# A change to a kernel

A Trainium2 kernel in raw Bass. Each change is traced through the code before it is run; then its result is given, and at the end why.

## The inputs

The reference program's inputs, by name, type and shape:

~~~text
r_dense_features: float32 [2048, 128]
ids: int32 [2048, 26]
tbl_0: float32 [1250, 128]
tbl_1: float32 [1000, 128]
tbl_2: float32 [1250, 128]
tbl_3: float32 [12500, 128]
tbl_4: float32 [12500, 128]
tbl_5: float32 [12500, 128]
tbl_6: float32 [12500, 128]
tbl_7: float32 [1250, 128]
tbl_8: float32 [12500, 128]
tbl_9: float32 [12500, 128]
tbl_10: float32 [1000, 128]
tbl_11: float32 [125000, 128]
tbl_12: float32 [1250, 128]
tbl_13: float32 [1000, 128]
tbl_14: float32 [1000, 128]
tbl_15: float32 [1000, 128]
tbl_16: float32 [1250, 128]
tbl_17: float32 [12500, 128]
tbl_18: float32 [1250, 128]
tbl_19: float32 [1250, 128]
tbl_20: float32 [1250, 128]
tbl_21: float32 [12500, 128]
tbl_22: float32 [1000, 128]
tbl_23: float32 [1250, 128]
tbl_24: float32 [1250, 128]
tbl_25: float32 [1250, 128]
W_top1: float32 [607, 512]
b_top1: float32 [512]
W_top2: float32 [512, 256]
b_top2: float32 [256]
W_top3: float32 [256, 1]
~~~

## The kernel

This version passes the check below. Parts that the changes do not touch are left out, as marked.

~~~python
from contextlib import ExitStack
import numpy as np
import concourse.bass as bass
from concourse import mybir
F32 = mybir.dt.float32
F32R = mybir.dt.float32r
I32 = mybir.dt.int32
ALU = mybir.AluOpType
ACT = mybir.ActivationFunctionType
P = 128
FEATURES = 26
VECTORS = FEATURES + 1
DIM = 128
BATCH = 2048
TILES = BATCH // P
TILES_PER_UNIT = 2
UNITS = TILES // TILES_PER_UNIT
UNIT = TILES_PER_UNIT * P
ONE_HOT = [1, 10, 13, 14, 15, 22, 0]
GATHERED = [f for f in range(FEATURES) if f not in ONE_HOT]
ONE_HOT_TABLES = len(ONE_HOT)
ORDER = [0] + [f + 1 for f in GATHERED] + [f + 1 for f in ONE_HOT]
TRANSPOSED = 1 + len(GATHERED)
PER_BANK = 4
BANKFULS = TRANSPOSED // PER_BANK
SLOT = 32
SAMPLES_PER_GROUP = P // SLOT
GROUPS = P // SAMPLES_PER_GROUP
UNIT_GROUPS = TILES_PER_UNIT * GROUPS
BATCH_GROUPS = 8
BATCHES = GROUPS // BATCH_GROUPS
ROW_STEP = VECTORS + 1
PAIR_J = VECTORS - 1
PAIR_K = (VECTORS - 1) // 2
PAIRS = VECTORS * (VECTORS - 1) // 2
PAIR_CHUNKS = 3
PAIR_ROWS = PAIRS // PAIR_CHUNKS
J_PER_CHUNK = PAIR_ROWS // PAIR_K
HIDDEN1 = 512
HIDDEN2 = 256
H1_CHUNKS = HIDDEN1 // P
H2_CHUNKS = HIDDEN2 // P
ONE_HOT_RING = 12
PREFILL = 8
BEFORE_SCORES = 10
# ... lines 46 to 68 left out
def dlrm_tower(nc, dense, ids, one_hot_ids, tables, w1, w2, mlp_columns, out):
# ... lines 70 to 80 left out
    w1_pairs = w1[2 * DIM :, :].rearrange("(c r) o -> r c o", r=PAIR_ROWS)
    products = nc.dram_tensor("products_scratch", [VECTORS * VECTORS, UNIT], F32).ap()
# ... lines 83 to 86 left out
    with ctx:
        def sb(name, shape, dt=F32):
            return ctx.enter_context(nc.sbuf_tensor(name, shape, dt))
        def pb(name, shape, dt=F32):
            return ctx.enter_context(nc.psum_tensor(name, shape, dt))
        def sem(name):
            return ctx.enter_context(nc.semaphore(name))
# ... lines 94 to 97 left out
        E = sb("E", [P, 2, TILES_PER_UNIT, P * SLOT])
# ... lines 99 to 106 left out
        dense_t = sb("dense_t", [P, 2, SAMPLES_PER_GROUP, TILES_PER_UNIT, GROUPS])
        pairs_t = sb("pairs_t", [P, PAIR_CHUNKS, UNIT])
        pairs_hi = sb("pairs_hi", [P, PAIR_CHUNKS, UNIT], F32R)
        pairs_lo = sb("pairs_lo", [P, PAIR_CHUNKS, UNIT], F32R)
        w1_dense = sb("w1_dense", [P, HIDDEN1])
        w1_pair_hi = sb("w1_pair_hi", [P, PAIR_CHUNKS, HIDDEN1], F32R)
        w1_pair_lo = sb("w1_pair_lo", [P, PAIR_CHUNKS, HIDDEN1], F32R)
# ... lines 114 to 118 left out
        b1_sb = columns[:, :H1_CHUNKS]
        b2_sb = columns[:, H1_CHUNKS : H1_CHUNKS + H2_CHUNKS]
        w3_sb = columns[:, H1_CHUNKS + H2_CHUNKS :]
        h1 = sb("h1", [P, H1_CHUNKS, UNIT])
        w1_dense_parts = h1[:].rearrange("p c x -> p (c x)").rearrange("p (h o) -> p h o", h=2)
        h2 = sb("h2", [P, H2_CHUNKS, TILES_PER_UNIT, P])
        scores = sb("scores", [P, TILES_PER_UNIT, P])
# ... lines 126 to 129 left out
        acc = [pb(f"acc{b}", [P, 2 * UNIT]) for b in range(2)]
# ... lines 131 to 147 left out
        mlp_done = sem("mlp_done")
        ones_ready = sem("ones_ready")
        partial_scores_done = sem("partial_scores_done")
        scores_done = sem("scores_done")
        acc_read = sem("acc_read")
        dots_done = [sem(f"dots_done{b}") for b in range(2)]
        dots_read = [sem(f"dots_read{b}") for b in range(2)]
        prods_stored = sem("prods_stored")
        pairs_landed = sem("pairs_landed")
        last_stored = sem("last_stored")
        last_landed = sem("last_landed")
        weights_landed = sem("weights_landed")
        w1_hi_done = sem("w1_hi_done")
        w1_ready = sem("w1_ready")
        pairs_hi_done = sem("pairs_hi_done")
        pairs_ready = sem("pairs_ready")
        out_stored = sem("out_stored")
        WEIGHT_LOADS = 4
        HIDDEN = H1_CHUNKS + H2_CHUNKS
        ACC_MLP = HIDDEN + 1
        PER_UNIT = ONE_HOT_TABLES + ACC_MLP
        assert PER_UNIT % 2 == 0
        def is_unit(u, which):
            return isinstance(u, int) and u == which
        def uses_before(u):
            return (u - 1) * PER_UNIT + (ONE_HOT_TABLES + len(early))
        def lookup_use(u, k):
            if is_unit(u, 0):
                return k
            if is_unit(u, 1) and k in early:
                return ONE_HOT_TABLES + k
            if k in late:
                return uses_before(u) + (k - late.start)
            return uses_before(u - 1) + (len(late) + k + HIDDEN * (k >= 1) + (k >= 2))
        def mlp_use(u):
            if is_unit(u, UNITS - 1):
                return mlp_use(u - 1) + ACC_MLP
            return uses_before(u + 1) + (len(late) + (0 if is_unit(u, UNITS - 2) else 1))
        def any_unit(u):
            return u if isinstance(u, int) else 3
        def lookup_bank(u, k):
            return acc[lookup_use(any_unit(u), k) % 2]
        def mlp_bank(u, i):
            return acc[(mlp_use(any_unit(u)) + i) % 2]
        def scores_bank(u):
            return mlp_bank(u, HIDDEN + (0 if is_unit(u, UNITS - 2) else 1))
        READS = BATCHES * TILES_PER_UNIT // 2
        def e_out(q, j, n0, n):
            v = E[:, q, j, :].rearrange("p (g s n) -> p n s g", n=SLOT, s=SAMPLES_PER_GROUP)
            return v[:, n0 : n0 + n, :, :]
        def last_bank(j, i):
            return acc[(mlp_use(UNITS - 1) + j * ACC_MLP + i) % 2]
        def ahead(engine, count):
            if not isinstance(count, int):
                engine.compute_val(count)
            return count
        def wait(engine, semaphore, count):
            if not (isinstance(count, int) and count == 0):
                engine.wait_ge(semaphore, count)
        def all_units(engine, unit):
            unit(0, 0)
            with engine.Fori(0, UNITS // 2 - 1) as pair:
                for q in (1, 0):
                    unit(pair * 2 + (2 - q), q)
            unit(UNITS - 1, 1)
        block = ctx.enter_context(nc.Block())
        def load_pairs(engine, part, cols, landed):
            if part < PAIR_CHUNKS:
                j0 = part * J_PER_CHUNK
                j1 = min(j0 + J_PER_CHUNK, PAIR_J)
                dst = pairs_t[0 : (j1 - j0) * PAIR_K, part, cols]
                src = products_diag[j0:j1, 1 : PAIR_K + 1, cols]
            else:
                main = (PAIR_J - (PAIR_CHUNKS - 1) * J_PER_CHUNK) * PAIR_K
                dst = pairs_t[main:PAIR_ROWS, PAIR_CHUNKS - 1, cols]
                src = products_diag[0 : PAIR_ROWS - main, PAIR_K + 1, cols]
            engine.dma_start(dst, src).then_inc(landed, 16)
        def store_tile(engine, j, s, stored):
            engine.dma_start(
                products_store_tile[:, :, j, s, :],
                prods[s * SLOT : s * SLOT + VECTORS, :, j * GROUPS : (j + 1) * GROUPS],
            ).then_inc(stored, 16)
        def pairs_hi_out(engine, mlps, cols):
            if mlps_landed := (UNITS * 64 + 32 if is_unit(mlps, UNITS) else None):
                engine.wait_ge(pairs_landed, mlps_landed)
                engine.wait_ge(last_landed, 32)
            else:
                engine.wait_ge(pairs_landed, (mlps + 1) * 64)
            nc.scalar.copy(pairs_hi[:PAIR_ROWS, :, cols], pairs_t[:PAIR_ROWS, :, cols]).then_inc(pairs_hi_done, 1)
        def pairs_lo_out(engine, mlps, cols):
            engine.wait_ge(pairs_hi_done, mlps + 1)
            nc.vector.tensor_tensor(
                pairs_lo[:PAIR_ROWS, :, cols], pairs_t[:PAIR_ROWS, :, cols],
                pairs_hi[:PAIR_ROWS, :, cols].bitcast(F32), ALU.subtract,
            ).then_inc(pairs_ready, 1)
        def move_last_tile(engine, first, stored, landed):
            for b in range(2):
                engine.wait_ge(dots_read[b], UNITS * READS)
            engine.wait_ge(pairs_landed, UNITS * 64)
            for s in range(first, SAMPLES_PER_GROUP, 2):
                store_tile(engine, 1, s, stored)
            engine.wait_ge(prods_stored, UNITS * 64 + 32)
            engine.wait_ge(last_stored, 32)
            engine.wait_ge(acc_read, mlp_use(UNITS - 2) + H1_CHUNKS)
            for part in range(first, PAIR_CHUNKS + 1, 2):
                load_pairs(engine, part, slice(P, UNIT), landed)
        @block.gpsimd
        def _(pool):
            nc.gpsimd.memset(identity[:], 0.0).then_inc(identity_blank, 1)
            for kind, chunks in enumerate(chunk_kinds):
                nc.gpsimd.iota(
                    row_number_i[:, kind, :chunks], pattern=[[1, chunks]], base=0, channel_multiplier=chunks
                ).then_inc(iota_done, 1)
            pool.wait_ge(identity_blank, 1)
            nc.gpsimd.affine_select(
                out=identity[:], in_=identity[:], compare_op=ALU.not_equal, fill=1.0, base=0,
                pattern=[[-1, P]], channel_multiplier=1,
            ).then_inc(identity_ready, 1)
            pool.wait_ge(ids_landed, 16)
            def unit(u, q):
                nc.gpsimd.tensor_copy(
                    idx[:, q, :], ids_all[:, bass.ds(u * (TILES_PER_UNIT * FEATURES), TILES_PER_UNIT * FEATURES)]
                ).then_inc(idx_ready, 1)
                idx_count = ahead(pool, u + 1)
                for j in range(TILES_PER_UNIT):
                    for i, f in enumerate(GATHERED):
                        n = i + 1
                        if n == 1 or n % PER_BANK == 0:
                            pool.wait_ge(ids_landed, 16)
                            if j == 0 and n == 1:
                                pool.wait_ge(idx_ready, idx_count)
                            wait(pool, turned_done[j][n // PER_BANK], u)
                        col = j * FEATURES + f
                        pool.indirect_dma_start(
                            out=rows[:, j, n, :], out_offset=None, in_=tables[f],
                            in_offset=bass.IndirectOffsetOnAxis(ap=idx[:, q, col : col + 1], axis=0),
                        ).then_inc(rows_landed[j][n // PER_BANK], 16)
            all_units(pool, unit)
            move_last_tile(pool, 1, last_stored, last_landed)
        @block.sync
        def _(sp):
            sp.dma_start(ids_all[:], ids_v).then_inc(ids_landed, 16)
            def load_spread(u, part):
                if not is_unit(u, 0):
                    made_count = ahead(sp, u * total_chunks if part else (u - 1) * total_chunks + early_chunks)
# ... lines 293 to 295 left out
                sp.dma_start(
                    ids_spread[part][:].rearrange("p k x -> p (k x)"),
                    one_hot_ids[bass.ds(u, 1), first * UNIT : (first + tables_here) * UNIT].partition_broadcast(P),
                ).then_inc(spread_landed[part], 16)
            def load_dense(u):
                if not (is_unit(u, 0)):
# ... lines 302 to 329 left out
            def unit(u, q):
                if not (is_unit(u, UNITS - 1)):
                    load_spread(u + 1, 1)
                    load_dense(u + 1)
                    load_spread(u + 2, 0)
                if is_unit(u, UNITS - 1):
                    return last_unit()
                dots_count = ahead(sp, (u + 1) * READS)
                pairs_count = ahead(sp, u * 64)
                for b in range(2):
                    sp.wait_ge(dots_read[b], dots_count)
                wait(sp, pairs_landed, pairs_count)
                for s in range(SAMPLES_PER_GROUP):
                    sp.dma_start(
                        products_store[:, :, s, :], prods[s * SLOT : s * SLOT + VECTORS, :, :]
                    ).then_inc(prods_stored, 16)
                free_count = mlp_use(u - 1) + H1_CHUNKS if not (is_unit(u, 0)) else 0
                free_count = ahead(sp, free_count)
                sp.wait_ge(prods_stored, (u + 1) * 64)
                wait(sp, acc_read, free_count)
                for part in range(PAIR_CHUNKS + 1):
                    load_pairs(sp, part, slice(0, UNIT), pairs_landed)
            def last_unit():
                u = UNITS - 1
                for b in range(2):
                    sp.wait_ge(dots_read[b], u * READS + READS // 2)
                sp.wait_ge(pairs_landed, u * 64)
                for s in range(SAMPLES_PER_GROUP):
                    store_tile(sp, 0, s, prods_stored)
                sp.wait_ge(prods_stored, (u + 1) * 64)
                sp.wait_ge(acc_read, mlp_use(u - 1) + H1_CHUNKS)
                for part in range(PAIR_CHUNKS + 1):
                    load_pairs(sp, part, slice(0, P), pairs_landed)
                move_last_tile(sp, 0, prods_stored, pairs_landed)
            all_units(sp, unit)
            sp.wait_ge(acc_read, mlp_use(UNITS - 1) + TILES_PER_UNIT * ACC_MLP)
            sp.dma_start(out_v, y[:]).then_inc(out_stored, 16)
            sp.wait_ge(out_stored, 16)
        def tile_steps(u, j):
            if j == 0:
                if is_unit(u, 0):
                    return
                lookups = [(u, k) for k in late]
                if not is_unit(u, UNITS - 1):
                    lookups.append((u + 1, 0))
                after_bankful = {0: 1, 2: 1, 3: 1, 4: len(lookups) - 3}
            else:
                if is_unit(u, UNITS - 1):
                    return
                lookups = [(u + 1, k) for k in early[0 if is_unit(u, 0) else 1 :]]
                after_bankful = {1: 1, 3: 1, 4: len(lookups) - 2}
            for g in range(BANKFULS):
                yield "turn", g
                for _ in range(after_bankful.get(g, 0)):
                    yield "look up", lookups.pop(0)
                if g == 1 and j == 1 and not is_unit(u, 0):
                    yield "scores", None
        def batch_quadrants(j, batch, b):
            g0 = j * GROUPS + batch * BATCH_GROUPS
            for s in range(SAMPLES_PER_GROUP):
                lo = s * SLOT
                src = dots[b][lo : lo + VECTORS, :, s * VECTORS : (s + 1) * VECTORS]
                dst = prods[lo : lo + VECTORS, :, g0 : g0 + BATCH_GROUPS].rearrange("p m g -> p g m")
                yield dst, src
        @block.scalar
        def _(act):
            def lookup_out(u, bank, q, k):
                act.wait_ge(one_hot_used, u * total_chunks + first_chunk[k] + chunks_of[k])
                n = TRANSPOSED + k
                for j in range(TILES_PER_UNIT):
                    dst = E[:, q, j, :].rearrange("p (g s n) -> p n s g", n=SLOT, s=SAMPLES_PER_GROUP)
                    last = nc.scalar.copy(
                        dst[:, n, :, :], bank[:, j * P : (j + 1) * P].rearrange("p (s g) -> p s g", g=GROUPS)
                    )
                last.then_inc(acc_read, 1)
            def turn_out(u, q, j, g):
                act.wait_ge(turned_done[j][g], u + 1)
                bank = (j * BANKFULS + g) % 2
                src = turned[bank][:, :, :].rearrange("p n (s g) -> p n s g", g=GROUPS)
                if g == 0:
                    nc.scalar.copy(dense_t[:, q, :, j, :], src[:, 0, :, :])
                nc.scalar.copy(e_out(q, j, g * PER_BANK, PER_BANK), src).then_inc(turned_read[bank], 1)
            def prologue_out(k):
                lookup_out(0, acc[k % 2], 0, k)
                if 1 <= k <= BANKFULS:
                    turn_out(0, 0, 0, k - 1)
            for k in range(ONE_HOT_TABLES):
                act.wait_ge(table_landed[k], 16)
                r, c, c0 = rows_of[k], chunks_of[k], first_chunk[k]
                nc.scalar.copy(
                    table_hi[:r, c0 : c0 + c, :], staging[:r, c0 : c0 + c, :]
                ).then_inc(hi_done, 1)
                if k >= 1:
                    prologue_out(k - 1)
            act.wait_ge(weights_landed, 16 * WEIGHT_LOADS)
            nc.scalar.copy(w1_pair_hi[:PAIR_ROWS], w1_pair).then_inc(w1_hi_done, 1)
            prologue_out(ONE_HOT_TABLES - 1)
            def hidden_out(u, done, bank, cols, after):
                act.wait_ge(weights_landed, 16 * WEIGHT_LOADS)
                n = cols.stop - cols.start
                for i in range(HIDDEN):
                    act.wait_ge(mlp_done, done + (i + 1))
                    src = bank(i)[:, :n]
                    if i < H1_CHUNKS:
                        last = nc.scalar.activation(h1[:, i, cols], src, ACT.Relu, bias=b1_sb[:, i : i + 1])
                    else:
                        c = i - H1_CHUNKS
                        if i == H1_CHUNKS:
                            wait(act, scores_done, u)
                        if n == UNIT:
                            dst = h2[:, c, :, :].rearrange("p j (s g) -> p s j g", g=GROUPS)
                            src = src.rearrange("p (s j g) -> p s j g", j=TILES_PER_UNIT, g=GROUPS)
                        else:
                            dst = h2[:, c, cols.start // P, :]
                        last = nc.scalar.activation(dst, src, ACT.Relu, bias=b2_sb[:, c : c + 1])
                    last.then_inc(acc_read, 1)
                    after(i)
            def score_out(done, bank, col, n):
                act.wait_ge(mlp_done, done + ACC_MLP)
                nc.scalar.copy(y[:, bass.ds(col, n)], bank[:, :n]).then_inc(acc_read, 1)
            def unit(u, q):
                def unit_score_out():
                    score_out((u - 1) * ACC_MLP, scores_bank(u - 1), (u - 1) * TILES_PER_UNIT, TILES_PER_UNIT)
                for j in range(TILES_PER_UNIT):
                    for kind, x in tile_steps(u, j):
                        if kind == "turn":
                            turn_out(u, q, j, x)
                        elif kind == "scores":
                            unit_score_out()
                        else:
                            to, k = x
                            lookup_out(to, lookup_bank(to, k), q if to is u else 1 - q, k)
                    if j == 0 and is_unit(u, 0):
                        act.wait_ge(w1_ready, 1)
                    elif j == 0:
                        act.wait_ge(prods_stored, u * 64)
                    for batch in range(0, BATCHES, 2):
                        act.wait_ge(dots_done[0], u * READS + ((j * BATCHES + batch) // 2 + 1))
                        for dst, src in batch_quadrants(j, batch, 0):
                            last = nc.scalar.copy(dst, src)
                        last.then_inc(dots_read[0], 1)
                        if j == 0 and batch == 0 and not is_unit(u, 0):
                            pairs_hi_out(act, u - 1, slice(0, UNIT))
                    if j == 0 and not is_unit(u, 0):
                        hidden_out(
                            u - 1, (u - 1) * ACC_MLP, lambda i: mlp_bank(u - 1, i), slice(0, UNIT),
                            lambda i: turn_out(u, q, 1, i) if is_unit(u, UNITS - 1) and i < BANKFULS else None,
                        )
                    if j == 1 and is_unit(u, UNITS - 1):
                        unit_score_out()
            def last_mlp_out(j):
                done = (UNITS - 1 + j) * ACC_MLP
                pairs_hi_out(act, UNITS - 1 + j, slice(j * P, (j + 1) * P))
                hidden_out(
                    UNITS - 1 + j, done, lambda i: last_bank(j, i), slice(j * P, (j + 1) * P), lambda i: None
                )
                score_out(done, last_bank(j, ACC_MLP - 1), (UNITS - 1) * TILES_PER_UNIT + j, 1)
            all_units(act, unit)
            for j in range(TILES_PER_UNIT):
                last_mlp_out(j)
        one_hot_order = [(k, c) for k in range(ONE_HOT_TABLES) for c in range(chunks_of[k])]
        def ring_used(u, i):
            last = i - ONE_HOT_RING
            if last < 0:
                last = max(x for x in range(total_chunks) if x % ONE_HOT_RING == i) - total_chunks
            return u * total_chunks + last + 1
        @block.vector
        def _(dve):
            def one_hots(u, first, end):
                for i in range(first, end):
                    k, c = one_hot_order[i]
                    r = rows_of[k]
                    if not (is_unit(u, 0) and i < ONE_HOT_RING):
                        dve.wait_ge(one_hot_used, ring_used(u, i))
                    kind = chunk_kinds.index(chunks_of[k])
                    nc.vector.tensor_scalar(
                        one_hot[:r, i % ONE_HOT_RING, :],
                        ids_spread[k in late][:r, k - late.start if k in late else k, :], row_number[:r, kind, c : c + 1],
                        None, ALU.is_equal,
                    ).then_inc(one_hot_ready, 1)
            def zero_pads(q):
                nc.vector.memset(
                    E[:, q, :, :].rearrange("p j (x n) -> p (j x) n", n=SLOT)[:, :, VECTORS:SLOT], 0.0
                ).then_inc(pads_zeroed, 1)
            def make_scores(mlps, read, tile):
                dve.wait_ge(acc_read, read)
                wait(dve, mlp_done, mlps * ACC_MLP)
                nc.vector.tensor_scalar(
                    scores[:, tile, :], h2[:, 0, tile, :], w3_sb[:, 0:1], None, ALU.mult
                ).then_inc(partial_scores_done, 1)
                dve.wait_ge(partial_scores_done, mlps + 1)
                nc.vector.scalar_tensor_tensor(
                    scores[:, tile, :], h2[:, 1, tile, :], w3_sb[:, 1:2], scores[:, tile, :], ALU.mult, ALU.add
                ).then_inc(scores_done, 1)
            nc.vector.memset(ones[:], 1.0).then_inc(ones_ready, 1)
            zero_pads(0)
            dve.wait_ge(iota_done, len(chunk_kinds))
            for kind, chunks in enumerate(chunk_kinds):
                nc.vector.tensor_copy(
                    row_number[:, kind, :chunks], row_number_i[:, kind, :chunks]
                ).then_inc(row_number_done, 1)
            dve.wait_ge(row_number_done, len(chunk_kinds))
            for k in range(ONE_HOT_TABLES):
                r, c, c0 = rows_of[k], chunks_of[k], first_chunk[k]
# ... lines 534 to 549 left out
            def unit(u, q):
                for j in range(TILES_PER_UNIT):
# ... lines 552 to 554 left out
                    elif j == 0:
                        one_hots(u, early_chunks + PREFILL, total_chunks)
                        if not is_unit(u, UNITS - 1):
                            dve.wait_ge(spread_landed[0], (u + 2) * 16)
                            made = first_chunk[1]
                            one_hots(u + 1, 0, made)
                    else:
                        if not (is_unit(u, 0) or is_unit(u, UNITS - 1)):
                            one_hots(u + 1, made, made + BEFORE_SCORES)
                            made += BEFORE_SCORES
                        if not is_unit(u, 0):
                            make_scores(u - 1, mlp_use(u - 1) + HIDDEN, slice(0, TILES_PER_UNIT))
                        if not is_unit(u, UNITS - 1):
                            one_hots(u + 1, made, early_chunks)
                    if j == 0 and is_unit(u, 0):
                        dve.wait_ge(w1_ready, 1)
                    elif j == 0:
                        dve.wait_ge(prods_stored, u * 64)
                    for batch in range(1, BATCHES, 2):
                        dve.wait_ge(dots_done[1], u * READS + ((j * BATCHES + batch) // 2 + 1))
                        for dst, src in batch_quadrants(j, batch, 1):
                            last = nc.vector.tensor_copy(dst, src)
                        last.then_inc(dots_read[1], 1)
                        if j == 0 and batch == 1 and not is_unit(u, 0):
                            pairs_lo_out(dve, u - 1, slice(0, UNIT))
                        if j == 1 and batch == 1 and not is_unit(u, UNITS - 1):
                            dve.wait_ge(spread_landed[1], (u + 2) * 16)
                            one_hots(u + 1, early_chunks, early_chunks + PREFILL)
                    if j == 0 and is_unit(u, 0):
                        dve.wait_ge(lo_done, ONE_HOT_TABLES)
                        zero_pads(1)
                        nc.vector.tensor_tensor(
                            w1_dense[:], w1_dense_parts[:, 0, :], w1_dense_parts[:, 1, :], ALU.add
                        ).then_inc(w1_ready, 1)
            all_units(dve, unit)
            for j in range(TILES_PER_UNIT):
                pairs_lo_out(dve, UNITS - 1 + j, slice(j * P, (j + 1) * P))
                make_scores(
                    UNITS - 1 + j, mlp_use(UNITS - 1) + j * ACC_MLP + HIDDEN, slice(j, j + 1)
                )
        @block.tensor
        def _(pe):
            def lookup(u, use, bank, k):
                c0 = first_chunk[k]
                if not (isinstance(use, int) and use < 2):
                    pe.wait_ge(acc_read, use - 1)
                for i in range(c0, c0 + chunks_of[k]):
                    r = rows_of[k]
                    pe.wait_ge(one_hot_ready, u * total_chunks + i + 1)
                    hot = one_hot[:r, i % ONE_HOT_RING, :]
                    nc.tensor.matmul(bank[:, :UNIT], table_hi[:r, i, :], hot, start=(i == c0), stop=False)
                    nc.tensor.matmul(
                        bank[:, :UNIT], table_lo[:r, i, :], hot, start=False, stop=(i == c0 + chunks_of[k] - 1)
                    ).then_inc(one_hot_used, 1)
            def turn(u, j, g):
                i = j * BANKFULS + g
                if g == 0:
                    pe.wait_ge(dense_landed, (u + 1) * 16)
                    pe.wait_ge(rows_landed[j][g], (u + 1) * (16 * (PER_BANK - 1)))
                else:
                    pe.wait_ge(rows_landed[j][g], (u + 1) * (16 * PER_BANK))
                wait(pe, turned_read[i % 2], u * BANKFULS + i // 2)
                for n in range(PER_BANK):
                    last = nc.tensor.transpose(
                        turned[i % 2][:, n, :], rows[:, j, g * PER_BANK + n, :], identity[:]
                    )
                last.then_inc(turned_done[j][g], 1)
# ... lines 622 to 628 left out
            def dot_products(u, q, j):
                if j == 0:
                    pe.wait_ge(acc_read, lookup_use(u, ONE_HOT_TABLES - 1) + 1)
                    pe.wait_ge(pads_zeroed, 1 if is_unit(u, 0) else 2)
                for b in range(2):
                    i = (j + 1) * BANKFULS
                    pe.wait_ge(turned_read[b], u * BANKFULS + (i + 1 - b) // 2)
                for batch in range(BATCHES):
                    b = batch % 2
                    wait(pe, dots_read[b], u * READS + (j * BATCHES + batch) // 2)
                    for x in range(BATCH_GROUPS):
                        at = (batch * BATCH_GROUPS + x) * P
                        four = E[:, q, j, at : at + P]
                        last = nc.tensor.matmul(
                            dots[b][: P - SLOT + VECTORS, x, : SAMPLES_PER_GROUP * VECTORS].rearrange(
                                "p (s m) -> p s m", m=VECTORS
                            ),
                            four[:, : P - SLOT + VECTORS],
                            four.rearrange("p (s m) -> p s m", m=SLOT)[:, :, :VECTORS],
                            start=True, stop=True,
                        )
                    last.then_inc(dots_done[b], 1)
            def hidden_layers(use, bank_of, mlps, dense_cols, cols, after):
                n = cols.stop - cols.start
                pe.wait_ge(w1_ready, 2)
                pe.wait_ge(weights_landed, 16 * WEIGHT_LOADS)
                for i in range(H1_CHUNKS):
                    bank = bank_of(i)[:, :n]
                    pe.wait_ge(acc_read, use + (i - 1))
                    outs = slice(i * P, (i + 1) * P)
                    nc.tensor.matmul(bank, w1_dense[:, outs], dense_cols, start=True, stop=False)
                    if i == 0:
                        pe.wait_ge(pairs_ready, mlps + 1)
                    for c in range(PAIR_CHUNKS):
                        pairs_of = [(w1_pair_hi, pairs_hi), (w1_pair_lo, pairs_hi), (w1_pair_hi, pairs_lo)]
                        for w, x in pairs_of:
                            last = nc.tensor.matmul(
                                bank, w[:PAIR_ROWS, c, outs], x[:PAIR_ROWS, c, cols],
                                start=False, stop=(c == PAIR_CHUNKS - 1 and x is pairs_lo),
                            )
                    last.then_inc(mlp_done, 1)
                    after(i)
                for i in range(H2_CHUNKS):
                    bank = bank_of(H1_CHUNKS + i)[:, :n]
                    for c in range(H1_CHUNKS):
                        pe.wait_ge(acc_read, use + (max(c + 1, H1_CHUNKS - 1) if i == 0 else H1_CHUNKS))
                        last = nc.tensor.matmul(
                            bank, w2_sb[:, c, i * P : (i + 1) * P], h1[:, c, cols],
                            start=(c == 0), stop=(c == H1_CHUNKS - 1),
                        )
                    last.then_inc(mlp_done, 1)
                    after(H1_CHUNKS + i)
            def sum_scores(mlps, bank, tiles):
                pe.wait_ge(scores_done, mlps)
                for x, j in enumerate(tiles):
                    last = nc.tensor.matmul(bank[:, x : x + 1], scores[:, j, :], ones[:], start=True, stop=True)
                last.then_inc(mlp_done, 1)
            def unit(u, q):
                for j in range(TILES_PER_UNIT):
                    for kind, x in tile_steps(u, j):
                        if kind == "turn":
                            turn(u, j, x)
                        elif kind == "scores":
                            sum_scores(u, scores_bank(u - 1), range(TILES_PER_UNIT))
                        else:
                            to, k = x
                            lookup(to, lookup_use(to, k), lookup_bank(to, k), k)
                    dot_products(u, q, j)
                    if j == 0 and not is_unit(u, 0):
                        hidden_layers(
                            mlp_use(u - 1), lambda i: mlp_bank(u - 1, i), u - 1,
                            dense_t[:, 1 - q, :, :, :].rearrange("p s j g -> p (s j g)"), slice(0, UNIT),
                            lambda i: turn(u, 1, i) if is_unit(u, UNITS - 1) and i < BANKFULS else None,
                        )
                    if j == 1 and is_unit(u, UNITS - 1):
                        sum_scores(u, scores_bank(u - 1), range(TILES_PER_UNIT))
            all_units(pe, unit)
            for j in range(TILES_PER_UNIT):
                hidden_layers(
                    mlp_use(UNITS - 1) + j * ACC_MLP, lambda i: last_bank(j, i), UNITS - 1 + j,
                    dense_t[:, 1, :, j, :], slice(j * P, (j + 1) * P), lambda i: None,
                )
                sum_scores(UNITS + j, last_bank(j, ACC_MLP - 1), range(j, j + 1))
def kernel(**inputs):
    import concourse.bacc as bacc
    from concourse.bass_utils import run_bass_kernel_spmd
# ... lines 715 to 729 left out
    ap = {
        name: nc.dram_tensor(name, a.shape, mybir.dt.from_np(a.dtype), kind="ExternalInput").ap()
        for name, a in placed.items()
    }
    out = nc.dram_tensor("out", (BATCH, 1), F32, kind="ExternalOutput").ap()
# ... lines 735 to 741 left out
~~~

## The check

Each version is built for the chip and then run in the instruction-level simulator with its race detector on. The run must end, and the outputs must be finite and agree with the reference within bounds. A version can fail by a data race, a semaphore race, a deadlock, NaN or inf, wrong values, a read of memory that it has not written, or a refusal by the build. The simulator fills memory that was never written with NaN and refuses most reads of bytes that still belong to an earlier tile.

## Change 1, to the kernel above

~~~diff
--- before.py
+++ after.py
@@ -119,6 +119,7 @@
         b1_sb = columns[:, :H1_CHUNKS]
         b2_sb = columns[:, H1_CHUNKS : H1_CHUNKS + H2_CHUNKS]
         w3_sb = columns[:, H1_CHUNKS + H2_CHUNKS :]
+        w1_last = E[:PAIR_ROWS, 0, 0, : PAIR_CHUNKS * HIDDEN1].rearrange("p (c o) -> p c o", c=PAIR_CHUNKS)
         h1 = sb("h1", [P, H1_CHUNKS, UNIT])
         w1_dense_parts = h1[:].rearrange("p c x -> p (c x)").rearrange("p (h o) -> p h o", h=2)
         h2 = sb("h2", [P, H2_CHUNKS, TILES_PER_UNIT, P])
@@ -159,6 +160,7 @@
         weights_landed = sem("weights_landed")
         w1_hi_done = sem("w1_hi_done")
         w1_ready = sem("w1_ready")
+        w1_last_landed = sem("w1_last_landed")
         pairs_hi_done = sem("pairs_hi_done")
         pairs_ready = sem("pairs_ready")
         out_stored = sem("out_stored")
@@ -180,8 +182,6 @@
                 return uses_before(u) + (k - late.start)
             return uses_before(u - 1) + (len(late) + k + HIDDEN * (k >= 1) + (k >= 2))
         def mlp_use(u):
-            if is_unit(u, UNITS - 1):
-                return mlp_use(u - 1) + ACC_MLP
             return uses_before(u + 1) + (len(late) + (0 if is_unit(u, UNITS - 2) else 1))
         def any_unit(u):
             return u if isinstance(u, int) else 3
@@ -190,13 +190,18 @@
         def mlp_bank(u, i):
             return acc[(mlp_use(any_unit(u)) + i) % 2]
         def scores_bank(u):
-            return mlp_bank(u, HIDDEN + (0 if is_unit(u, UNITS - 2) else 1))
+            return mlp_bank(u, HIDDEN + 1)
+        SCORES_AFTER = 2
+        def last_use(j, i):
+            return mlp_use(UNITS - 2) + (HIDDEN + j * ACC_MLP + i + (i >= SCORES_AFTER))
+        def last_scores_use(j):
+            return mlp_use(UNITS - 2) + (HIDDEN + j * ACC_MLP + (SCORES_AFTER if j < TILES_PER_UNIT else 0))
+        def last_done(use):
+            return use + 1 - mlp_use(UNITS - 2) + (UNITS - 2) * ACC_MLP
         READS = BATCHES * TILES_PER_UNIT // 2
         def e_out(q, j, n0, n):
             v = E[:, q, j, :].rearrange("p (g s n) -> p n s g", n=SLOT, s=SAMPLES_PER_GROUP)
             return v[:, n0 : n0 + n, :, :]
-        def last_bank(j, i):
-            return acc[(mlp_use(UNITS - 1) + j * ACC_MLP + i) % 2]
         def ahead(engine, count):
             if not isinstance(count, int):
                 engine.compute_val(count)
@@ -227,29 +232,16 @@
                 products_store_tile[:, :, j, s, :],
                 prods[s * SLOT : s * SLOT + VECTORS, :, j * GROUPS : (j + 1) * GROUPS],
             ).then_inc(stored, 16)
-        def pairs_hi_out(engine, mlps, cols):
-            if mlps_landed := (UNITS * 64 + 32 if is_unit(mlps, UNITS) else None):
-                engine.wait_ge(pairs_landed, mlps_landed)
-                engine.wait_ge(last_landed, 32)
-            else:
-                engine.wait_ge(pairs_landed, (mlps + 1) * 64)
-            nc.scalar.copy(pairs_hi[:PAIR_ROWS, :, cols], pairs_t[:PAIR_ROWS, :, cols]).then_inc(pairs_hi_done, 1)
-        def pairs_lo_out(engine, mlps, cols):
-            engine.wait_ge(pairs_hi_done, mlps + 1)
-            nc.vector.tensor_tensor(
-                pairs_lo[:PAIR_ROWS, :, cols], pairs_t[:PAIR_ROWS, :, cols],
-                pairs_hi[:PAIR_ROWS, :, cols].bitcast(F32), ALU.subtract,
-            ).then_inc(pairs_ready, 1)
-        def move_last_tile(engine, first, stored, landed):
+        def move_last_tile(engine, parts, stored, landed):
             for b in range(2):
                 engine.wait_ge(dots_read[b], UNITS * READS)
             engine.wait_ge(pairs_landed, UNITS * 64)
-            for s in range(first, SAMPLES_PER_GROUP, 2):
+            for s in parts:
                 store_tile(engine, 1, s, stored)
-            engine.wait_ge(prods_stored, UNITS * 64 + 32)
-            engine.wait_ge(last_stored, 32)
+            engine.wait_ge(prods_stored, UNITS * 64 + 48)
+            engine.wait_ge(last_stored, 16)
             engine.wait_ge(acc_read, mlp_use(UNITS - 2) + H1_CHUNKS)
-            for part in range(first, PAIR_CHUNKS + 1, 2):
+            for part in parts:
                 load_pairs(engine, part, slice(P, UNIT), landed)
         @block.gpsimd
         def _(pool):
@@ -283,7 +275,7 @@
                             in_offset=bass.IndirectOffsetOnAxis(ap=idx[:, q, col : col + 1], axis=0),
                         ).then_inc(rows_landed[j][n // PER_BANK], 16)
             all_units(pool, unit)
-            move_last_tile(pool, 1, last_stored, last_landed)
+            move_last_tile(pool, [3], last_stored, last_landed)
         @block.sync
         def _(sp):
             sp.dma_start(ids_all[:], ids_v).then_inc(ids_landed, 16)
@@ -352,6 +344,9 @@
             def last_unit():
                 u = UNITS - 1
                 for b in range(2):
+                    sp.wait_ge(dots_done[b], u * READS)
+                sp.dma_start(w1_last, w1_pairs).then_inc(w1_last_landed, 16)
+                for b in range(2):
                     sp.wait_ge(dots_read[b], u * READS + READS // 2)
                 sp.wait_ge(pairs_landed, u * 64)
                 for s in range(SAMPLES_PER_GROUP):
@@ -360,9 +355,9 @@
                 sp.wait_ge(acc_read, mlp_use(u - 1) + H1_CHUNKS)
                 for part in range(PAIR_CHUNKS + 1):
                     load_pairs(sp, part, slice(0, P), pairs_landed)
-                move_last_tile(sp, 0, prods_stored, pairs_landed)
+                move_last_tile(sp, [0, 1, 2], prods_stored, pairs_landed)
             all_units(sp, unit)
-            sp.wait_ge(acc_read, mlp_use(UNITS - 1) + TILES_PER_UNIT * ACC_MLP)
+            sp.wait_ge(acc_read, last_scores_use(TILES_PER_UNIT) + 1)
             sp.dma_start(out_v, y[:]).then_inc(out_stored, 16)
             sp.wait_ge(out_stored, 16)
         def tile_steps(u, j):
@@ -384,6 +379,8 @@
                     yield "look up", lookups.pop(0)
                 if g == 1 and j == 1 and not is_unit(u, 0):
                     yield "scores", None
+        def turns_after(i):
+            return [] if i >= H1_CHUNKS else [i, *range(H1_CHUNKS, BANKFULS)] if i == H1_CHUNKS - 1 else [i]
         def batch_quadrants(j, batch, b):
             g0 = j * GROUPS + batch * BATCH_GROUPS
             for s in range(SAMPLES_PER_GROUP):
@@ -424,18 +421,18 @@
             act.wait_ge(weights_landed, 16 * WEIGHT_LOADS)
             nc.scalar.copy(w1_pair_hi[:PAIR_ROWS], w1_pair).then_inc(w1_hi_done, 1)
             prologue_out(ONE_HOT_TABLES - 1)
-            def hidden_out(u, done, bank, cols, after):
+            def hidden_out(mlps, done, bank, cols, hidden, after):
                 act.wait_ge(weights_landed, 16 * WEIGHT_LOADS)
                 n = cols.stop - cols.start
-                for i in range(HIDDEN):
-                    act.wait_ge(mlp_done, done + (i + 1))
+                for i in hidden:
+                    act.wait_ge(mlp_done, done(i))
                     src = bank(i)[:, :n]
                     if i < H1_CHUNKS:
                         last = nc.scalar.activation(h1[:, i, cols], src, ACT.Relu, bias=b1_sb[:, i : i + 1])
                     else:
                         c = i - H1_CHUNKS
                         if i == H1_CHUNKS:
-                            wait(act, scores_done, u)
+                            wait(act, scores_done, mlps)
                         if n == UNIT:
                             dst = h2[:, c, :, :].rearrange("p j (s g) -> p s j g", g=GROUPS)
                             src = src.rearrange("p (s j g) -> p s j g", j=TILES_PER_UNIT, g=GROUPS)
@@ -445,17 +442,17 @@
                     last.then_inc(acc_read, 1)
                     after(i)
             def score_out(done, bank, col, n):
-                act.wait_ge(mlp_done, done + ACC_MLP)
+                act.wait_ge(mlp_done, done)
                 nc.scalar.copy(y[:, bass.ds(col, n)], bank[:, :n]).then_inc(acc_read, 1)
             def unit(u, q):
-                def unit_score_out():
-                    score_out((u - 1) * ACC_MLP, scores_bank(u - 1), (u - 1) * TILES_PER_UNIT, TILES_PER_UNIT)
                 for j in range(TILES_PER_UNIT):
                     for kind, x in tile_steps(u, j):
                         if kind == "turn":
                             turn_out(u, q, j, x)
                         elif kind == "scores":
-                            unit_score_out()
+                            score_out(
+                                u * ACC_MLP, scores_bank(u - 1), (u - 1) * TILES_PER_UNIT, TILES_PER_UNIT
+                            )
                         else:
                             to, k = x
                             lookup_out(to, lookup_bank(to, k), q if to is u else 1 - q, k)
@@ -469,24 +466,39 @@
                             last = nc.scalar.copy(dst, src)
                         last.then_inc(dots_read[0], 1)
                         if j == 0 and batch == 0 and not is_unit(u, 0):
-                            pairs_hi_out(act, u - 1, slice(0, UNIT))
+                            act.wait_ge(pairs_landed, u * 64)
+                            nc.scalar.copy(pairs_hi[:PAIR_ROWS], pairs_t[:PAIR_ROWS]).then_inc(pairs_hi_done, 1)
                     if j == 0 and not is_unit(u, 0):
-                        hidden_out(
-                            u - 1, (u - 1) * ACC_MLP, lambda i: mlp_bank(u - 1, i), slice(0, UNIT),
-                            lambda i: turn_out(u, q, 1, i) if is_unit(u, UNITS - 1) and i < BANKFULS else None,
-                        )
-                    if j == 1 and is_unit(u, UNITS - 1):
-                        unit_score_out()
+                        unit_hidden_out(u, q, range(H1_CHUNKS))
+                    if j == (1 if is_unit(u, UNITS - 1) else 0) and not is_unit(u, 0):
+                        unit_hidden_out(u, q, range(H1_CHUNKS, HIDDEN))
+            def unit_hidden_out(u, q, hidden):
+                def after(i):
+                    if is_unit(u, UNITS - 1):
+                        for g in turns_after(i):
+                            turn_out(u, q, 1, g)
+                hidden_out(
+                    u - 1, lambda i: (u - 1) * ACC_MLP + (i + 1), lambda i: mlp_bank(u - 1, i), slice(0, UNIT),
+                    hidden, after,
+                )
             def last_mlp_out(j):
-                done = (UNITS - 1 + j) * ACC_MLP
-                pairs_hi_out(act, UNITS - 1 + j, slice(j * P, (j + 1) * P))
+                def after(i):
+                    if i == SCORES_AFTER - 1:
+                        last_score_out(j)
                 hidden_out(
-                    UNITS - 1 + j, done, lambda i: last_bank(j, i), slice(j * P, (j + 1) * P), lambda i: None
+                    UNITS - 1 + j, lambda i: last_done(last_use(j, i)), lambda i: acc[last_use(j, i) % 2],
+                    slice(j * P, (j + 1) * P), range(HIDDEN), after,
                 )
-                score_out(done, last_bank(j, ACC_MLP - 1), (UNITS - 1) * TILES_PER_UNIT + j, 1)
+            def last_score_out(j):
+                use = last_scores_use(j)
+                col, n = ((UNITS - 2) * TILES_PER_UNIT, TILES_PER_UNIT) if j == 0 else (
+                    (UNITS - 1) * TILES_PER_UNIT + (j - 1), 1
+                )
+                score_out(last_done(use), acc[use % 2], col, n)
             all_units(act, unit)
             for j in range(TILES_PER_UNIT):
                 last_mlp_out(j)
+            last_score_out(TILES_PER_UNIT)
         one_hot_order = [(k, c) for k in range(ONE_HOT_TABLES) for c in range(chunks_of[k])]
         def ring_used(u, i):
             last = i - ONE_HOT_RING
@@ -511,9 +523,9 @@
                 nc.vector.memset(
                     E[:, q, :, :].rearrange("p j (x n) -> p (j x) n", n=SLOT)[:, :, VECTORS:SLOT], 0.0
                 ).then_inc(pads_zeroed, 1)
-            def make_scores(mlps, read, tile):
+            def make_scores(mlps, read, done, tile):
                 dve.wait_ge(acc_read, read)
-                wait(dve, mlp_done, mlps * ACC_MLP)
+                wait(dve, mlp_done, done)
                 nc.vector.tensor_scalar(
                     scores[:, tile, :], h2[:, 0, tile, :], w3_sb[:, 0:1], None, ALU.mult
                 ).then_inc(partial_scores_done, 1)
@@ -562,8 +574,9 @@
                         if not (is_unit(u, 0) or is_unit(u, UNITS - 1)):
                             one_hots(u + 1, made, made + BEFORE_SCORES)
                             made += BEFORE_SCORES
-                        if not is_unit(u, 0):
-                            make_scores(u - 1, mlp_use(u - 1) + HIDDEN, slice(0, TILES_PER_UNIT))
+                            make_scores(
+                                u - 1, mlp_use(u - 1) + HIDDEN, (u - 1) * ACC_MLP, slice(0, TILES_PER_UNIT)
+                            )
                         if not is_unit(u, UNITS - 1):
                             one_hots(u + 1, made, early_chunks)
                     if j == 0 and is_unit(u, 0):
@@ -576,7 +589,11 @@
                             last = nc.vector.tensor_copy(dst, src)
                         last.then_inc(dots_read[1], 1)
                         if j == 0 and batch == 1 and not is_unit(u, 0):
-                            pairs_lo_out(dve, u - 1, slice(0, UNIT))
+                            dve.wait_ge(pairs_hi_done, u)
+                            nc.vector.tensor_tensor(
+                                pairs_lo[:PAIR_ROWS], pairs_t[:PAIR_ROWS], pairs_hi[:PAIR_ROWS].bitcast(F32),
+                                ALU.subtract,
+                            ).then_inc(pairs_ready, 1)
                         if j == 1 and batch == 1 and not is_unit(u, UNITS - 1):
                             dve.wait_ge(spread_landed[1], (u + 2) * 16)
                             one_hots(u + 1, early_chunks, early_chunks + PREFILL)
@@ -587,10 +604,11 @@
                             w1_dense[:], w1_dense_parts[:, 0, :], w1_dense_parts[:, 1, :], ALU.add
                         ).then_inc(w1_ready, 1)
             all_units(dve, unit)
+            u = UNITS - 2
+            make_scores(u, mlp_use(u) + HIDDEN, u * ACC_MLP, slice(0, TILES_PER_UNIT))
             for j in range(TILES_PER_UNIT):
-                pairs_lo_out(dve, UNITS - 1 + j, slice(j * P, (j + 1) * P))
                 make_scores(
-                    UNITS - 1 + j, mlp_use(UNITS - 1) + j * ACC_MLP + HIDDEN, slice(j, j + 1)
+                    UNITS - 1 + j, last_use(j, HIDDEN - 1) + 1, last_done(last_scores_use(j)), slice(j, j + 1)
                 )
         @block.tensor
         def _(pe):
@@ -648,36 +666,57 @@
                             start=True, stop=True,
                         )
                     last.then_inc(dots_done[b], 1)
-            def hidden_layers(use, bank_of, mlps, dense_cols, cols, after):
-                n = cols.stop - cols.start
+            def unit_use(u):
+                return lambda i: mlp_use(u) + i
+            def first_layer(use, bank_of, dense_cols, add_pairs, n, after):
                 pe.wait_ge(w1_ready, 2)
                 pe.wait_ge(weights_landed, 16 * WEIGHT_LOADS)
                 for i in range(H1_CHUNKS):
                     bank = bank_of(i)[:, :n]
-                    pe.wait_ge(acc_read, use + (i - 1))
+                    pe.wait_ge(acc_read, use(i) - 1)
                     outs = slice(i * P, (i + 1) * P)
                     nc.tensor.matmul(bank, w1_dense[:, outs], dense_cols, start=True, stop=False)
+                    add_pairs(i, bank, outs).then_inc(mlp_done, 1)
+                    after(i)
+            def split_pairs(mlps):
+                def add(i, bank, outs):
                     if i == 0:
                         pe.wait_ge(pairs_ready, mlps + 1)
                     for c in range(PAIR_CHUNKS):
-                        pairs_of = [(w1_pair_hi, pairs_hi), (w1_pair_lo, pairs_hi), (w1_pair_hi, pairs_lo)]
-                        for w, x in pairs_of:
+                        for w, x in ((w1_pair_hi, pairs_hi), (w1_pair_lo, pairs_hi), (w1_pair_hi, pairs_lo)):
                             last = nc.tensor.matmul(
-                                bank, w[:PAIR_ROWS, c, outs], x[:PAIR_ROWS, c, cols],
+                                bank, w[:PAIR_ROWS, c, outs], x[:PAIR_ROWS, c, :],
                                 start=False, stop=(c == PAIR_CHUNKS - 1 and x is pairs_lo),
                             )
-                    last.then_inc(mlp_done, 1)
-                    after(i)
+                    return last
+                return add
+            def whole_pairs(j):
+                def add(i, bank, outs):
+                    if i == 0:
+                        pe.wait_ge(w1_last_landed, 16)
+                        pe.wait_ge(pairs_landed, UNITS * 64 + j * 48)
+                        if j == 1:
+                            pe.wait_ge(last_landed, 16)
+                    for c in range(PAIR_CHUNKS):
+                        last = nc.tensor.matmul(
+                            bank, w1_last[:, c, outs], pairs_t[:PAIR_ROWS, c, j * P : (j + 1) * P],
+                            start=False, stop=(c == PAIR_CHUNKS - 1),
+                        )
+                    return last
+                return add
+            def second_layer(use, bank_of, cols):
+                n = cols.stop - cols.start
                 for i in range(H2_CHUNKS):
                     bank = bank_of(H1_CHUNKS + i)[:, :n]
+                    pe.wait_ge(acc_read, use(H1_CHUNKS + i) - 1)
                     for c in range(H1_CHUNKS):
-                        pe.wait_ge(acc_read, use + (max(c + 1, H1_CHUNKS - 1) if i == 0 else H1_CHUNKS))
+                        if i == 0 and c == H1_CHUNKS - 1:
+                            pe.wait_ge(acc_read, use(c) + 1)
                         last = nc.tensor.matmul(
                             bank, w2_sb[:, c, i * P : (i + 1) * P], h1[:, c, cols],
                             start=(c == 0), stop=(c == H1_CHUNKS - 1),
                         )
                     last.then_inc(mlp_done, 1)
-                    after(H1_CHUNKS + i)
             def sum_scores(mlps, bank, tiles):
                 pe.wait_ge(scores_done, mlps)
                 for x, j in enumerate(tiles):
@@ -695,20 +734,28 @@
                             lookup(to, lookup_use(to, k), lookup_bank(to, k), k)
                     dot_products(u, q, j)
                     if j == 0 and not is_unit(u, 0):
-                        hidden_layers(
-                            mlp_use(u - 1), lambda i: mlp_bank(u - 1, i), u - 1,
-                            dense_t[:, 1 - q, :, :, :].rearrange("p s j g -> p (s j g)"), slice(0, UNIT),
-                            lambda i: turn(u, 1, i) if is_unit(u, UNITS - 1) and i < BANKFULS else None,
+                        first_layer(
+                            unit_use(u - 1), lambda i: mlp_bank(u - 1, i),
+                            dense_t[:, 1 - q, :, :, :].rearrange("p s j g -> p (s j g)"),
+                            split_pairs(u - 1), UNIT, lambda i: turns_between(u, i),
                         )
-                    if j == 1 and is_unit(u, UNITS - 1):
-                        sum_scores(u, scores_bank(u - 1), range(TILES_PER_UNIT))
+                    if j == (1 if is_unit(u, UNITS - 1) else 0) and not is_unit(u, 0):
+                        second_layer(unit_use(u - 1), lambda i: mlp_bank(u - 1, i), slice(0, UNIT))
+            def turns_between(u, i):
+                if is_unit(u, UNITS - 1):
+                    for g in turns_after(i):
+                        turn(u, 1, g)
+            def last_scores(j):
+                use = last_scores_use(j)
+                sum_scores(UNITS - 1 + j, acc[use % 2], range(TILES_PER_UNIT) if j == 0 else range(j - 1, j))
             all_units(pe, unit)
             for j in range(TILES_PER_UNIT):
-                hidden_layers(
-                    mlp_use(UNITS - 1) + j * ACC_MLP, lambda i: last_bank(j, i), UNITS - 1 + j,
-                    dense_t[:, 1, :, j, :], slice(j * P, (j + 1) * P), lambda i: None,
+                first_layer(
+                    lambda i: last_use(j, i), lambda i: acc[last_use(j, i) % 2], dense_t[:, 1, :, j, :], whole_pairs(j), P,
+                    lambda i: last_scores(j) if i == SCORES_AFTER - 1 else None,
                 )
-                sum_scores(UNITS + j, last_bank(j, ACC_MLP - 1), range(j, j + 1))
+                second_layer(lambda i: last_use(j, i), lambda i: acc[last_use(j, i) % 2], slice(j * P, (j + 1) * P))
+            last_scores(TILES_PER_UNIT)
 def kernel(**inputs):
     import concourse.bacc as bacc
     from concourse.bass_utils import run_bass_kernel_spmd
~~~

### Trace

1. Hunks in diff order.
 - `w1_last`: a view of `E[:117, 0, 0, :1536]` as [117, 3, 512] fp32; no new space. New semaphore `w1_last_landed`.
 - `mlp_use` loses its branch for the last unit; `scores_bank` becomes `HIDDEN + 1`; `last_use`, `last_scores_use` and `last_done` are new; `last_bank` goes.
 - `pairs_hi_out` and `pairs_lo_out` go; `move_last_tile` takes `parts`: pool [3], sp [0, 1, 2].
 - sp: load of `w1_last` in `last_unit`; new final `acc_read` count.
 - act: `turns_after`, split `hidden_out`, `last_score_out`.
 - dve: `make_scores` gains `done`; unit 6's call moves behind the loop.
 - pe: `first_layer`, `split_pairs`, `whole_pairs`, `second_layer`, `last_scores`.

2. Constants: UNITS 8, HIDDEN 6, ACC_MLP 7, PER_UNIT 14, BATCHES 4, READS 4, BANKFULS 5. `all_units` gives unit 0 q=0, odd units q=1, unit 6 q=0, unit 7 q=1.

3. Is `E[:, 0, 0]` free when `sp.dma_start(w1_last, w1_pairs)` runs? Unit 6 (q=0) reads it last. In unit 6 the lookups for unit 7 go to `1 - q` = 1, and unit 7 writes q=1 only. sp waits `dots_done[b] >= u * READS` = 28 for both b; each unit adds 4 per b, so 28 is the end of unit 6's dot products. Their PE waits (`turned_read`, `acc_read`, `pads_zeroed`) put the act and dve writes before them. Closed by the `dots_done` wait. The PE read is behind `pe.wait_ge(w1_last_landed, 16)`, a single DMA's full count. 1536 of 4096 columns is in bounds.

4. Do the new operands suit the PE? `w1_last` and `pairs_t` are both fp32 in SBUF with 117 partitions, N = 128, the same dtype as the `w1_dense` matmul of that group. All 117 rows of chunk 2 are filled: 8*13 = 104 from part 2 and 13 from part 3. Whether `w1_pairs` has the row order of `w1_pair` rests partly on lines left out (`pair_rows`, `top1_row_order`); its definition `"(c r) o -> r c o"` agrees with `PAIR_ROWS` and nothing printed contradicts it.

5. Do the store and load counts add up? Tile 0 of unit 7 takes `prods_stored` and `pairs_landed` to 512. Then sp stores s = 0, 1, 2 (+48 = 560) and pool stores s = 3 (`last_stored` 16). Both wait for 560 and 16. sp loads parts 0 to 2 (`pairs_landed` 560), pool part 3 (`last_landed` 16). `whole_pairs(0)` waits 512, `whole_pairs(1)` 560 and 16. sp waits for 512 before any further increment, so no partial count can meet these waits. Overwriting `pairs_t` waits `acc_read >= mlp_use(6) + 4`, after unit 6's pair matmuls, which stand behind `pairs_ready`. Closed.

6. Bank numbering, M = `mlp_use(6)`. Unit 6's hidden chunks are M to M+5. Tail 0: h1 chunks 0, 1 at M+6, M+7; scores of unit 6 at M+8; h1 chunks 2, 3 at M+9, M+10; h2 at M+11, M+12. Tail 1: M+13, M+14; scores M+15; M+16, M+17; M+18, M+19. Last scores: M+20. PE and act use the same order. `last_done(M+6)` = 7 + 42 = 49; by then 42 plus six hidden chunks = 48 have been counted, so 49 is right. For units 1 to 6, `u * ACC_MLP` is (u-1)*7 + 7, and the scores bank is M_u + 7 after the lookup at M_u + 6. The numbering is consistent.

7. Do the layers wait for their banks? `first_layer` waits `use(i) - 1`, meaning use(i) - 2 has been read. `second_layer` in tail 0 waits M+10 (h1 chunk 2 read), then `use(3) + 1` = M+11 before c = 3. Both are sufficient. In unit 7 the turns are [0], [1], [2], [3, 4] on both PE and act, and the second layer follows the j=1 dot products on both. No cycle appears there.

8. Do h2 and `scores` survive? Act's h2 write in tail 0 waits `scores_done` 7, that is `make_scores(6)`; tail 1 waits 8. `make_scores(7)` waits `mlp_done` `last_done(M+8)` = 51, the scores matmul of unit 6, so `scores` is not overwritten early. `make_scores(8)` waits 58. Closed.

9. Is the bank of `last_scores(0)` free? It is `acc[(M+8) % 2]`, the bank of use M+6. Freeing M+6 takes `acc_read >= M+7`, which act raises after `h1[:, 0, cols]` has been read from `bank[:, :128]`.
 PE's waits up to that point: for chunk i=0, M+5; for i=1, `use(1) - 1` = M+6. Then `after(1)` calls `sum_scores(7, ...)`, whose only wait is `pe.wait_ge(scores_done, mlps)` with 7.

10. Does `scores_done` 7 bring M+7 with it? Its producer is `make_scores(u, mlp_use(u) + HIDDEN, u * ACC_MLP, ...)` with u = 6: it waits `acc_read >= M+6` and `mlp_done >= 42`. M+6 means use M+5 was read, unit 6's last h2 chunk. Nothing in the chain covers use M+6. The wait M+7+1 for chunk 2 comes after the scores matmul.
 In units 1 to 6 the same helper was safe: scores at M_u+7 follow M_u+5 in the bank, and `make_scores` waits M_u+6. In the tail, two first-layer chunks of the next MLP stand between, so the inherited wait is one read short.

11. The consequence: `nc.tensor.matmul(bank[:, x : x + 1], ...)` writes columns 0 and 1 with `start=True` while act's activation may still be reading columns 0 to 127 of the same bank. The Trainium skill's PSUM page says engines accessing one bank and quadrant together raise a collision, and a semaphore must separate them. The time taken by chunk 1's four matmuls may let act finish, but that is no order.

12. Tail 1 repeats it: scores at M+15 reuse M+13's bank and need `acc_read >= M+14`; chunk 1 waits M+13 and `make_scores(7)` waits `last_use(0, 5) + 1` = M+13. The final one is sound: M+20 follows M+18, and `make_scores(8)` waits M+20.

13. Weighing: the `w1_last` overlay, the DMA counts and the use numbering close. The unordered pair of step 9, act's read of use M+6 against PE's scores write of M+8, stands on every schedule as a missing order, and is met before its twin in tail 1. Values may well be right on the simulated timing, so the race detector is the likely one to stop it. The forecast is a data race on an `acc` bank in the tail.

Verdict before the run: it fails with a data race (chance of passing: 8 in 100).

### Result

The version failed with a data race.

~~~text
PsumBankConflict: PSUM bank conflict (core 0): PE WRITE(acc0) and the earlier Activation READ(acc0) both use PSUM bank 6, partitions 0-31, and nothing orders them: the earlier instruction is Activation instruction #400 and engine PE is only synchronized with Activation instructions through #399.
Prior Instruction I-1272 : ACT Activation wait:S[mlp_done]>=49 out=[dt.float32@h1_set:[[1024, 128], [1, 128]]] in=[dt.float32@acc0_set:[[512, 128], [1, 128]], dt.float32@columns_set:[[8, 128], [1, 1]], 1, 0] func=ActivationFunctionType.Relu  update:S[acc_read]++1
Current Instruction I-4050 :  PE Matmult wait:S[scores_done]>=7 out=[dt.float32@acc0_set:[[512, 128], [1, 1]]] in=[dt.float32@ones_set:[[1, 128], [1, 1]], dt.float32@scores_set:[[256, 128], [1, 128]]] start_tensor_calc=True stop_tensor_calc=True tile_size=(128, 128) tile_position=(0, 0) 
~~~

## Trying a fix

Steps 9 and 10 found it: the PE Matmult behind `scores_done` 7 writes `acc0`, whose use M+6 Activation #400 (`mlp_done` 49) still reads; PE is synchronized only through #399. `last_scores` needs `acc_read` at `use - 1`, which also covers step 12's tail 1.

~~~diff
--- before.py
+++ after.py
@@ -748,4 +748,5 @@
             def last_scores(j):
                 use = last_scores_use(j)
+                pe.wait_ge(acc_read, use - 1)
                 sum_scores(UNITS - 1 + j, acc[use % 2], range(TILES_PER_UNIT) if j == 0 else range(j - 1, j))
             all_units(pe, unit)
~~~

The wait asks for M+7, M+14 and M+19, so uses M+6, M+13 and M+18 are read before their bank is written again. The Activation engine reaches each count from matmuls that PE issued earlier, so no cycle arises; the last wait is already implied by `make_scores`. No count changes. The remaining risk is a fault hidden behind this one: the row order of `w1_pairs`, resting on left-out lines, or the overlay of `w1_last` on `E`. Chance of passing: 87 in 100.

The patched version passed the check.

The run confirms that one wait closes both pairs, M+6 with M+8 and M+13 with M+15, in the simulator, the patched version not having been run on a chip. It cures the fault and keeps the change. For j = 2 the wait is redundant, as the forecast says. The overlap that it takes away, of these reads with the scores matmuls on the same bank, is the fault itself. The tail's `make_scores` calls could instead wait for M+7 and M+14.

## Why change 1 failed

The rule comes from the code: `acc` alternates by `use % 2`, so PE may write use n only after Activation has read use n-2, that is `acc_read >= n - 1`. Before the change the tail's scores use directly followed the two second-layer uses, so the wait in `make_scores` covered its bank.

The Trainium skill's PSUM page says the chip does not arbitrate two engines on one bank and quadrant, so a chip is exposed too.

The trace in hindsight. Steps 9, 10 and 12 decided it, and they hold. Recounted: M+8 and M+15 each wait one read short, while M+20 has the cover it needs; 512, 560, 28, 51 and 58 also hold.

Step 4's row order leaned on left-out lines; the patched version keeps that load and passed, which settles it for the check only. The overlay and the DMA counts of steps 3 and 5 passed with it.

To carry over. When work is moved between users of a two-bank PSUM rotation, recompute for each moved write which read frees its bank, and check that an inherited semaphore wait still reaches that count.
